# Attention kernel: value products, softmax sums and max-row matmuls gathered into one place per eight units, with the max pass running further ahead

A Trainium2 kernel in raw Bass, reviewed for correctness before it was run.

## The reference

~~~python
import numpy as np
import jax
import jax.numpy as jnp
def _softmax(x, axis=-1):
    return jax.nn.softmax(x, axis=axis)
def _gelu(x):
    return jax.nn.gelu(x, approximate=True)
def _silu(x):
    return jax.nn.silu(x)
def _sigmoid(x):
    return jax.nn.sigmoid(x)
def _layernorm(x, axis=-1, eps=1e-05):
    m = jnp.mean(x, axis=axis, keepdims=True)
    v = jnp.var(x, axis=axis, keepdims=True)
    return (x - m) / jnp.sqrt(v + eps)
def _scatter_add(tgt, idx, src, axis=0):
    return tgt.at[idx].add(src)
def _segment_sum(src, seg, n):
    return jax.ops.segment_sum(src, seg, n)
kernel_name = 'mk_conv_seq_d2_conv_nchw512_r2_a267be'
def setup_inputs(seed: int=0):
    np.random.seed(seed)
    _w = jnp.asarray
    def _rec_inputs():
        import jax
        import jax.numpy as jnp
        _gk = jax.random.key(seed)
        x = -0.0002928 + 1 * jax.random.normal(jax.random.fold_in(_gk, 1), (8, 256, 32, 32), jnp.float32)
        return x
    x = _rec_inputs()
    def _L0_conv_setup():
        import jax, jax.numpy as jnp
        import numpy as np
        B, C, H, W = (8, 256, 32, 32)
        NUM_HEADS = 8
        GROUPS = 32
        EPS = 1e-05
        def _group_norm(x, gamma, beta):
            b, c, h, w = x.shape
            xg = x.reshape(b, GROUPS, c // GROUPS, h, w)
            mean = xg.mean(axis=(2, 3, 4), keepdims=True)
            var = xg.var(axis=(2, 3, 4), keepdims=True)
            xn = ((xg - mean) * jax.lax.rsqrt(var + EPS)).reshape(b, c, h, w)
            return xn * gamma[None, :, None, None] + beta[None, :, None, None]
        key = jax.random.key(seed)
        ks = jax.random.split(key, 6)
        x = jax.random.normal(ks[0], (B, C, H, W), dtype=jnp.float32)
        gamma = jnp.ones((C,), dtype=jnp.float32)
        beta = jnp.zeros((C,), dtype=jnp.float32)
        w_qkv = jax.random.normal(ks[1], (3 * C, C), dtype=jnp.float32) * (1.0 / np.sqrt(C))
        b_qkv = jax.random.normal(ks[2], (3 * C,), dtype=jnp.float32) * 0.01
        w_proj = jax.random.normal(ks[3], (C, C), dtype=jnp.float32) * (0.02 / np.sqrt(C))
        b_proj = jax.random.normal(ks[4], (C,), dtype=jnp.float32) * 0.01
        return {'x': x, 'gamma': gamma, 'beta': beta, 'w_qkv': w_qkv, 'b_qkv': b_qkv, 'w_proj': w_proj, 'b_proj': b_proj}
    _L0_conv_all = _L0_conv_setup()
    _L0_conv_in = {k: v for k, v in _L0_conv_all.items() if k in ('gamma', 'beta', 'w_qkv', 'b_qkv', 'w_proj', 'b_proj')}
    del _L0_conv_all
    def _L1_conv_setup():
        import jax, jax.numpy as jnp
        import numpy as np
        GROUPS = 32
        EPS = 1e-05
        def group_norm(x, w, b):
            B, C, H, W = x.shape
            xg = x.reshape(B, GROUPS, C // GROUPS, H, W)
            mu = xg.mean(axis=(2, 3, 4), keepdims=True)
            var = xg.var(axis=(2, 3, 4), keepdims=True)
            xn = ((xg - mu) / jnp.sqrt(var + EPS)).reshape(B, C, H, W)
            return xn * w[None, :, None, None] + b[None, :, None, None]
        key = jax.random.key(seed)
        ks = jax.random.split(key, 4)
        B, C, H, W = (8, 256, 32, 32)
        x = jax.random.normal(ks[0], (B, C, H, W), dtype=jnp.float32)
        gn_w = jnp.ones((C,), dtype=jnp.float32)
        gn_b = jnp.zeros((C,), dtype=jnp.float32)
        qkv_w = jax.random.normal(ks[1], (3 * C, C), dtype=jnp.float32) * (1.0 / np.sqrt(C))
        proj_w = jax.random.normal(ks[2], (C, C), dtype=jnp.float32) * (1.0 / np.sqrt(C))
        proj_b = jnp.zeros((C,), dtype=jnp.float32)
        return {'x': x, 'gn_w': gn_w, 'gn_b': gn_b, 'qkv_w': qkv_w, 'proj_w': proj_w, 'proj_b': proj_b, 'num_heads': 8}
    _L1_conv_all = _L1_conv_setup()
    _L1_conv_in = {k: v for k, v in _L1_conv_all.items() if k in ('gn_w', 'gn_b', 'qkv_w', 'proj_w', 'proj_b')}
    del _L1_conv_all
    return {'x': x, 'L0_conv_gamma': _L0_conv_in['gamma'], 'L0_conv_beta': _L0_conv_in['beta'], 'L0_conv_w_qkv': _L0_conv_in['w_qkv'], 'L0_conv_b_qkv': _L0_conv_in['b_qkv'], 'L0_conv_w_proj': _L0_conv_in['w_proj'], 'L0_conv_b_proj': _L0_conv_in['b_proj'], 'L1_conv_gn_w': _L1_conv_in['gn_w'], 'L1_conv_gn_b': _L1_conv_in['gn_b'], 'L1_conv_qkv_w': _L1_conv_in['qkv_w'], 'L1_conv_proj_w': _L1_conv_in['proj_w'], 'L1_conv_proj_b': _L1_conv_in['proj_b']}
def reference(x, L0_conv_gamma, L0_conv_beta, L0_conv_w_qkv, L0_conv_b_qkv, L0_conv_w_proj, L0_conv_b_proj, L1_conv_gn_w, L1_conv_gn_b, L1_conv_qkv_w, L1_conv_proj_w, L1_conv_proj_b):
    import jax
    import jax.numpy as jnp
    def _L0_conv_ref(x, gamma, beta, w_qkv, b_qkv, w_proj, b_proj):
        import jax, jax.numpy as jnp
        import numpy as np
        B, C, H, W = (8, 256, 32, 32)
        NUM_HEADS = 8
        GROUPS = 32
        EPS = 1e-05
        def _group_norm(x, gamma, beta):
            b, c, h, w = x.shape
            xg = x.reshape(b, GROUPS, c // GROUPS, h, w)
            mean = xg.mean(axis=(2, 3, 4), keepdims=True)
            var = xg.var(axis=(2, 3, 4), keepdims=True)
            xn = ((xg - mean) * jax.lax.rsqrt(var + EPS)).reshape(b, c, h, w)
            return xn * gamma[None, :, None, None] + beta[None, :, None, None]
        b, c, h, w = x.shape
        nh = NUM_HEADS
        hd = c // nh
        s = h * w
        scale = 1.0 / float(hd) ** 0.25
        xn = _group_norm(x, gamma, beta)
        qkv = jnp.einsum('bchw,oc->bohw', xn, w_qkv) + b_qkv[None, :, None, None]
        qkv = qkv.reshape(b, nh, 3 * hd, s)
        q, k, v = (qkv[:, :, :hd], qkv[:, :, hd:2 * hd], qkv[:, :, 2 * hd:])
        m = jnp.einsum('bhcs,bhct->bhst', q * scale, k * scale)
        m = jax.nn.softmax(m, axis=-1)
        a = jnp.einsum('bhst,bhct->bhcs', m, v)
        a = a.reshape(b, c, h, w)
        out = jnp.einsum('bchw,oc->bohw', a, w_proj) + b_proj[None, :, None, None]
        return x + out
    def _L1_conv_ref(x, gn_w, gn_b, qkv_w, proj_w, proj_b, num_heads):
        import jax, jax.numpy as jnp
        import numpy as np
        GROUPS = 32
        EPS = 1e-05
        def group_norm(x, w, b):
            B, C, H, W = x.shape
            xg = x.reshape(B, GROUPS, C // GROUPS, H, W)
            mu = xg.mean(axis=(2, 3, 4), keepdims=True)
            var = xg.var(axis=(2, 3, 4), keepdims=True)
            xn = ((xg - mu) / jnp.sqrt(var + EPS)).reshape(B, C, H, W)
            return xn * w[None, :, None, None] + b[None, :, None, None]
        B, C, H, W = x.shape
        N = H * W
        head_dim = C // num_heads
        xn = group_norm(x, gn_w, gn_b)
        qkv = jnp.einsum('oc,bcn->bon', qkv_w, xn.reshape(B, C, N))
        qkv = qkv.reshape(B * num_heads, 3 * head_dim, N)
        q, k, v = jnp.split(qkv, 3, axis=1)
        scale = 1.0 / np.sqrt(np.sqrt(head_dim))
        attn = jax.nn.softmax(jnp.einsum('bct,bcs->bts', q * scale, k * scale), axis=-1)
        h = jnp.einsum('bts,bcs->bct', attn, v)
        h = h.reshape(B, C, N)
        out = jnp.einsum('oc,bcn->bon', proj_w, h) + proj_b[None, :, None]
        return out.reshape(B, C, H, W) + x
    def _gn(v, G=32, eps=1e-05):
        B_, C_, H_, W_ = v.shape
        g = v.reshape(B_, G, C_ // G, H_, W_)
        m = jnp.mean(g, axis=(2, 3, 4), keepdims=True)
        s = jnp.var(g, axis=(2, 3, 4), keepdims=True)
        return ((g - m) / jnp.sqrt(s + eps)).reshape(v.shape)
    def _ln_c(v, eps=1e-06):
        m = jnp.mean(v, axis=1, keepdims=True)
        s = jnp.var(v, axis=1, keepdims=True)
        return (v - m) / jnp.sqrt(s + eps)
    def _ln_t(v, eps=1e-05):
        m = jnp.mean(v, axis=-1, keepdims=True)
        s = jnp.var(v, axis=-1, keepdims=True)
        return (v - m) / jnp.sqrt(s + eps)
    def _to_tokens(v):
        B_, C_, H_, W_ = v.shape
        return v.reshape(B_, C_, H_ * W_).transpose(0, 2, 1)
    def _from_tokens(t, like):
        B_, C_, H_, W_ = like.shape
        return t.transpose(0, 2, 1).reshape(B_, C_, H_, W_)
    x = _L0_conv_ref(x, L0_conv_gamma, L0_conv_beta, L0_conv_w_qkv, L0_conv_b_qkv, L0_conv_w_proj, L0_conv_b_proj)
    x = _L1_conv_ref(x, L1_conv_gn_w, L1_conv_gn_b, L1_conv_qkv_w, L1_conv_proj_w, L1_conv_proj_b, 8)
    return x
_drawn_inputs = setup_inputs
def setup_inputs(seed=0):
    import zlib
    import numpy as np
    out = dict(_drawn_inputs(seed))
    spreads = {'L0_conv_gamma': (1.0, 0.6),
     'L0_conv_beta': (0.0, 0.8),
     'L1_conv_gn_w': (1.0, 0.2),
     'L1_conv_gn_b': (0.0, 0.1),
     'L1_conv_proj_b': (0.0, 0.1)}
    factors = {'L0_conv_w_qkv': 8.0,
     'L0_conv_b_qkv': 8.0,
     'L0_conv_w_proj': 8.0,
     'L0_conv_b_proj': 13.403}
    for name, (base, spread) in spreads.items():
        noise = np.random.default_rng([zlib.crc32(name.encode()), seed]).standard_normal(out[name].shape)
        drawn = base * np.exp(spread * noise) if base else spread * noise
        out[name] = jnp.asarray(drawn.astype(out[name].dtype))
    for name, factor in factors.items():
        out[name] = (out[name] * factor).astype(out[name].dtype)
    return out
~~~

## The kernel before

This version passed the check below.

~~~python
from contextlib import ExitStack
import numpy as np
import concourse.bass as bass
from concourse import mybir
F32 = mybir.dt.float32
F32R = mybir.dt.float32r
ALU = mybir.AluOpType
ACT = mybir.ActivationFunctionType
AX = mybir.AxisListType
LAYERS, B, C, S = 2, 8, 256, 1024
HEADS, GROUPS = 8, 32
EPS = 1e-5
HD = C // HEADS
SCALE = float(HD) ** -0.5
P = 128
CT = C // P
HG = HEADS // CT
NT = S // P
HALF = 512
NH = S // HALF
BLOCKS = LAYERS * B
SLOTS = BLOCKS * CT
UNITS = NH * NT * HG
KROWS = 3 * HD
MROW = KROWS
POOLED = 7
ADDS = POOLED - 1
POOLED_LAST = 4
QUARTERS = 2 * NH
STAGE_DMAS = 2 * 3
MAX_BANKS = 3
MAX_GROUP = HG * NH
LEAD = 4
AHEAD = NT * HG + LEAD
LATER = 1
PV_AT = 3
DENSE_AT = 1
SUMS_AT = 10
ROW_AT = 7
DIVIDE_AT = (1, 2, 2, 3)
BREAK_AT = 36
STATS_AT = (23, 26, 28, 33)
GN_AT = 51
NORMALISE_AT = (13, 17, 25, 29)
LOOP_FROM, LOOP_SLOTS = 1, 4
LOOPS = (SLOTS - 4) // LOOP_SLOTS
class Slot:
    def __init__(self, n, j, phase):
        self.n, self.j = n, j
        self.g = phase % 2
        self.qk = phase % 2
        self.v = (phase // 2) % 2
        self.phase = phase
def plain(n):
    return Slot(n, n // 2, n % 4)
def looped(i, k):
    return Slot(LOOP_SLOTS * i + LOOP_FROM + k, 2 * i + (LOOP_FROM + k) // 2, (LOOP_FROM + k) % 4)
def run_slots(eng, slot):
    slot(plain(0), first=True)
    with eng.Fori(0, LOOPS) as i:
        for k in range(LOOP_SLOTS):
            slot(looped(i, k))
    for n in range(LOOP_FROM + LOOPS * LOOP_SLOTS, SLOTS):
        slot(plain(n), has_next=n + 1 < SLOTS, has_second=n + 2 < SLOTS, has_third=n + 3 < SLOTS)
def max_unit_at(n, u):
    w = AHEAD + u
    return (n, w) if w < UNITS else (n + 1, w - UNITS)
def max_row_at(n, u):
    e = (AHEAD + u - ROW_AT) // MAX_GROUP
    return (n, e) if e < NT else (n + 1, e - NT)
def max_bank(u):
    if u < BREAK_AT:
        return u % MAX_BANKS
    return 1 if u == BREAK_AT else (u - 1) % MAX_BANKS
def attention_layers(nc, x, w_qkv, w_proj, pars, bias_v, bias_proj, ident_in, group_in, out):
    nc.disable_value_cache = True
    ctx = ExitStack()
    with ctx:
        def sb(name, shape, dt=F32):
            return ctx.enter_context(nc.sbuf_tensor(name, shape, dt))
        def bank(name):
            return ctx.enter_context(nc.psum_tensor(name, [P, HALF], F32))
        def sem(name):
            return ctx.enter_context(nc.semaphore(name))
        between = nc.dram_tensor("between", [B, CT, P, S], F32).ap()
        wq = sb("wq", [P, CT, 3 * C])
        wp = sb("wp", [P, CT, C])
        bv = sb("bv", [P, HALF])
        par = sb("par", [P, 2, 8])
        bp = sb("bp", [P, CT])
        ident = sb("ident", [P, P])
        group = sb("group", [P, P])
        ones = sb("ones", [P, HD])
        eps = sb("eps", [P, CT])
        neg_half = sb("neg_half", [P, CT])
        xn = [sb(f"xn{b}", [P, CT, S]) for b in range(2)]
        stats = sb("stats", [P, CT, NH, 6])
        mv = sb("mv", [P, CT, QUARTERS, 2])
        sq4 = sb("sq4", [P, CT, QUARTERS])
        channel_mv = sb("channel_mv", [P, CT, 2])
        inv_count = sb("inv_count", [P, CT, QUARTERS])
        sq = sb("sq", [P, CT])
        gm = sb("gm", [P, CT, 2])
        var = sb("var", [P, CT])
        rstd = sb("rstd", [P, CT])
        gn_a = sb("gn_a", [P, CT])
        gn_c = sb("gn_c", [P, CT])
        stage = {w: sb("stage_" + w, [P, S], F32R) for w in ("qh", "ql", "kh", "kl")}
        qs = [sb(f"qs{b}", [P, HG, S], F32R) for b in range(2)]
        ks = [sb(f"ks{b}", [P, HG, S], F32R) for b in range(2)]
        v = [sb(f"v{b}", [P, NT, C]) for b in range(2)]
        pt = [sb(f"pt{b}", [P, HG, HALF]) for b in range(4)]
        acc = [sb(f"acc{b}", [P, HG, HALF]) for b in range(NH)]
        raw_max = sb("raw_max", [P, 2, NT // NH, NH])
        neg_max = sb("neg_max", [P, 2, NT // NH])
        raw = sb("raw", [P, HALF])
        turned = sb("turned", [P, HALF])
        rden = sb("rden", [P, HALF // HD])
        att = sb("att", [P, CT, S])
        res = sb("res", [P, CT * NH, HALF])
        ps_t = [bank(f"ps_t{b}") for b in range(2)]
        ps_m = [bank(f"ps_m{b}") for b in range(MAX_BANKS)]
        ps_v = bank("ps_v")
        ps_d = bank("ps_d")
        ps_a = bank("ps_a")
        loaded = sem("constants_loaded")
        weights = sem("weights_loaded")
        wproj_loaded = sem("wproj_loaded")
        x_loaded = sem("x_loaded")
        res_loaded = sem("res_loaded")
        stored = sem("stored")
        staged = [sem(f"staged_head{h}") for h in range(HG)]
        constants_set = sem("constants_set")
        ones_row_set = sem("ones_row_set")
        bn_done = sem("bn_done")
        mv_done = sem("mv_done")
        mv_summed = sem("mv_summed")
        gm_ready = sem("gm_ready")
        gm_done = sem("gm_done")
        gn_step = sem("gn_step")
        xn_done = sem("xn_done")
        qk_ready = sem("qk_ready")
        qkh_done = sem("qkh_done")
        qkl_done = sem("qkl_done")
        v_ready = sem("v_ready")
        v_done = sem("v_done")
        proj_ready = sem("proj_ready")
        proj_done = sem("proj_done")
        sm_ready = sem("sm_ready")
        max_done = sem("max_done")
        neg_done = sem("neg_done")
        mrow_ready = sem("mrow_ready")
        mrow_done = sem("mrow_done")
        st_ready = sem("st_ready")
        exp_done = sem("exp_done")
        pv_done = sem("pv_done")
        pool_added = sem("pool_added")
        sum_ready = sem("sum_ready")
        raw_done = sem("raw_done")
        divide_step = sem("divide_step")
        norm_done = sem("norm_done")
        start_banks = [ps_d] + ps_m
        block = ctx.enter_context(nc.Block())
        @block.sync
        def _(sp):
            def load_block(layer, src, image, parity):
                for ct in range(CT):
                    sp.dma_start(xn[parity][:, ct, :], src[image, ct]).then_inc(x_loaded, 16)
                sp.dma_start(par[:, parity, :], pars[layer]).then_inc(x_loaded, 16)
            def load_weights(layer):
                sp.dma_start(wq[:, :, :], w_qkv[layer]).then_inc(weights, 16)
                sp.dma_start(bv[:, :], bias_v[layer]).then_inc(weights, 16)
            def load_residual(layer, src, image):
                for ct in range(CT):
                    sp.dma_start(res[:, NH * ct:NH * ct + NH, :],
                                 src[image, ct].rearrange("p (h s) -> p h s", h=NH)).then_inc(res_loaded, 16)
                sp.dma_start(bp[:, :], bias_proj[layer]).then_inc(res_loaded, 16)
            def store_block(dst, j, image):
                for piece in range(CT * NH):
                    sp.wait_ge(proj_done, CT * NH * j + piece + 1)
                    h, ct = piece // CT, piece % CT
                    sp.dma_start(dst[image, ct][:, h * HALF:(h + 1) * HALF],
                                 res[:, NH * ct + h, :]).then_inc(stored, 16)
            def stage_slot(n, b):
                sp.wait_ge(qkl_done, 4 * n + 4)
                for h in range(HG):
                    for dst, parts in ((ks[b], ("kh", "kl", "kh")), (qs[b], ("qh", "qh", "ql"))):
                        for r, part in enumerate(parts):
                            sp.dma_start(dst[HD * r:HD * (r + 1), h, :].bitcast(F32),
                                         stage[part][HD * h:HD * (h + 1), :].bitcast(F32)).then_inc(staged[h], 16)
            load_block(0, x, 0, 0)
            sp.dma_start(group[:, :], group_in).then_inc(loaded, 16)
            sp.dma_start(ident[:, :], ident_in).then_inc(loaded, 16)
            load_weights(0)
            sp.wait_ge(x_loaded, 48)
            load_block(0, x, 1, 1)
            sp.dma_start(wp[:, :, :], w_proj[0]).then_inc(wproj_loaded, 16)
            stage_slot(0, 0)
            stage_slot(1, 1)
            def body(i, next_layer, done_layer):
                nsrc = x if next_layer == 0 else between
                dsrc, ddst = (x, between) if done_layer == 0 else (between, out)
                for k in range(LOOP_SLOTS):
                    s = looped(i, k)
                    if isinstance(i, int) and s.n == 2 * B - 2:
                        sp.wait_ge(qk_ready, 4 * 2 * B)
                        sp.wait_ge(v_done, 4 * B)
                        load_weights(1)
                        sp.wait_ge(weights, 64)
                    if s.g == 1:
                        sp.wait_ge(qkl_done, 4 * (2 * s.j + 2))
                        load_block(next_layer, nsrc, s.j + 2 - B * next_layer, s.v)
                    sp.wait_ge(st_ready, UNITS * s.n)
                    stage_slot(s.n + 1, 1 - s.qk)
                    if s.g == 1:
                        if not (isinstance(s.j, int) and s.j == 0):
                            sp.wait_ge(stored, 16 * CT * NH * s.j)
                        load_residual(done_layer, dsrc, s.j - B * done_layer)
                        continue
                    store_block(ddst, s.j - 1, s.j - 1 - B * done_layer)
                    if isinstance(i, int) and s.j == B:
                        sp.dma_start(wp[:, :, :], w_proj[1]).then_inc(wproj_loaded, 16)
                        sp.wait_ge(wproj_loaded, 32)
            turn = B // 2 - 1
            body(0, 0, 0)
            with sp.Fori(1, turn) as i:
                body(i, 0, 0)
            body(turn, 1, 0)
            with sp.Fori(turn + 1, LOOPS) as i:
                body(i, 1, 1)
            for n in range(LOOP_FROM + LOOPS * LOOP_SLOTS, SLOTS):
                s = plain(n)
                if n + 1 < SLOTS:
                    sp.wait_ge(st_ready, UNITS * n)
                    stage_slot(n + 1, 1 - s.qk)
                if s.g == 1:
                    sp.wait_ge(stored, 16 * CT * NH * s.j)
                    load_residual(1, between, s.j - B)
                else:
                    store_block(out, s.j - 1, s.j - 1 - B)
            store_block(out, BLOCKS - 1, B - 1)
            sp.wait_ge(stored, 16 * CT * NH * BLOCKS)
        @block.tensor
        def _(pe):
            def aux_free(mrows, sums, stats_done=None):
                if not (isinstance(mrows, int) and mrows == 0):
                    pe.wait_ge(mrow_done, mrows)
                if not (isinstance(sums, int) and sums == 0):
                    pe.wait_ge(norm_done, sums)
                if stats_done is not None:
                    pe.wait_ge(gm_done, stats_done)
            def scores_t(s, u):
                hf, t, h = u // (NT * HG), u // HG % NT, u % HG
                if not (isinstance(s.n, int) and UNITS * s.n + u < 2):
                    pe.wait_ge(exp_done, UNITS * s.n + u - 1)
                if t == 0:
                    pe.wait_ge(mrow_done, NT * s.n + HG * hf + h + 1)
                pe.matmul(ps_t[u % 2][:, :], ks[s.qk][0:KROWS + 1, h, t * P:(t + 1) * P],
                          qs[s.qk][0:KROWS + 1, h, hf * HALF:(hf + 1) * HALF],
                          start=True, stop=True).then_inc(st_ready, 1)
            def scores_for_max(slot_n, slot_qk, u):
                n, w = max_unit_at(slot_n, u)
                b = slot_qk if w >= AHEAD else 1 - slot_qk
                hf, h, t, kf = w // (NT * HG), w // MAX_GROUP % HG, w // NH % (NT // NH), w % NH
                if w % MAX_GROUP == 0 and hf == 0:
                    pe.wait_ge(staged[h], 16 * STAGE_DMAS * (n + 1))
                back = next(k for k in range(1, UNITS) if max_bank((u - k) % UNITS) == max_bank(u))
                if not isinstance(n, int) or UNITS * n + w >= back:
                    pe.wait_ge(max_done, UNITS * n + w - back + 1)
                c = hf * HALF + t * P
                pe.matmul(ps_m[max_bank(u)][:, :], qs[b][0:KROWS, h, c:c + P],
                          ks[b][0:KROWS, h, kf * HALF:(kf + 1) * HALF],
                          start=True, stop=True).then_inc(sm_ready, 1)
            def max_rows(n, e, sums, stats_done=None):
                pe.wait_ge(neg_done, NT * n + e + 1)
                aux_free(NT * n + e, sums, stats_done)
                for t in range(NT // NH):
                    mm = pe.matmul(ps_a[MROW:MROW + 1, t * P:(t + 1) * P], neg_max[:, e % 2, t:t + 1],
                                   ident[:, :], start=True, stop=True)
                mm.then_inc(mrow_ready, 1)
            def weighted_values(s, hf, t):
                half = NH * s.n + hf
                pe.wait_ge(exp_done, HG * (NT * half + t + 1))
                if t == 0:
                    if not (isinstance(half, int) and half == 0):
                        pe.wait_ge(raw_done, half)
                    if hf == 0:
                        pe.wait_ge(v_done, 4 * s.j + 4)
                for h in range(HG):
                    c = (s.g * HG + h) * HD
                    mm = pe.matmul(ps_v[HD * h:HD * (h + 1), :], v[s.v][:, t, c:c + HD],
                                   pt[t % 4][:, h, :], start=(t == 0), stop=(t == NT - 1))
                mm.then_inc(pv_done, 1)
            def sums(s, hf, mrows, pooled=POOLED):
                half = NH * s.n + hf
                pe.wait_ge(pool_added, ADDS * half + pooled - 1)
                aux_free(mrows, half)
                tiles = [pt[t % 4] for t in range(pooled, NT)] + [acc[hf]]
                for k, tile in enumerate(tiles):
                    for h in range(HG):
                        mm = pe.matmul(ps_a[HD * h:HD * (h + 1), :], ones[:, :], tile[:, h, :],
                                       start=(k == 0), stop=(k == len(tiles) - 1))
                mm.then_inc(sum_ready, 1)
            def project_qk(g, parity, r, kt, bank=ps_d):
                which, hf = r // NH, r % NH
                c = which * C + g * P
                mm = pe.matmul(bank[:, :], wq[:, kt, c:c + P], xn[parity][:, kt, hf * HALF:(hf + 1) * HALF],
                               start=(kt == 0), stop=(kt == CT - 1))
                if kt == CT - 1:
                    mm.then_inc(qk_ready, 1)
            def project_v(parity, r, t, bank=ps_d):
                for kt in range(CT):
                    mm = pe.matmul(bank[:, t * C:(t + 1) * C], xn[parity][:, kt, (2 * r + t) * P:(2 * r + t + 1) * P],
                                   wq[:, kt, 2 * C:3 * C], start=(kt == 0), stop=(kt == CT - 1))
                if t == 1:
                    mm.then_inc(v_ready, 1)
            def project_out(piece, kt):
                hf, ct = piece // CT, piece % CT
                mm = pe.matmul(ps_d[:, :], wp[:, kt, ct * P:(ct + 1) * P],
                               att[:, kt, hf * HALF:(hf + 1) * HALF], start=(kt == 0), stop=(kt == CT - 1))
                if kt == CT - 1:
                    mm.then_inc(proj_ready, 1)
            def group_stats(j, mrows, nsums):
                pe.wait_ge(mv_summed, j + 1)
                aux_free(mrows, nsums)
                mm = pe.matmul(ps_a[:, 0:2 * CT], group[:, :], channel_mv[:, :, :], start=True, stop=True)
                mm.then_inc(gm_ready, 1)
            def dense(s, u, first, has_next, has_second):
                step = u // HG
                r, part = step // 2 % 4, step % 2
                if step < UNITS // HG // 2:
                    if s.g == 0 and not first:
                        if part == 0:
                            if r == 0:
                                pe.wait_ge(qkl_done, 4 * (s.n + 1) + 4)
                            else:
                                pe.wait_ge(proj_done, 4 * (s.j - 1) + r)
                            pe.wait_ge(norm_done, NH * s.n - 1 + r // CT)
                        project_out(r, part)
                    if s.g == 1 and has_second:
                        if part == 0:
                            if r == 0:
                                pe.wait_ge(qkl_done, 4 * (s.n + 1) + 4)
                            else:
                                pe.wait_ge(v_done, 4 * (s.j + 1) + r)
                        project_v(1 - s.v, r, part)
                elif has_second:
                    if part == 0:
                        if r:
                            pe.wait_ge(qkl_done, 4 * (s.n + 2) + r)
                        elif s.g == 1:
                            pe.wait_ge(v_done, 4 * (s.j + 1) + 4)
                        else:
                            pe.wait_ge(xn_done, CT * NH * (s.j + 2))
                            if not first:
                                pe.wait_ge(proj_done, 4 * s.j)
                    project_qk(s.g, 1 - s.v, r, part)
                elif not has_next and step >= LAST_OUT:
                    piece, part = (step - LAST_OUT) // 2, (step - LAST_OUT) % 2
                    if part == 0:
                        pe.wait_ge(proj_done, 4 * s.j + piece)
                        pe.wait_ge(norm_done, NH * s.n + 1)
                    project_out(piece, part)
            def slot(s, first=False, has_next=True, has_second=True, has_third=True):
                prev = None if first else Slot(s.n - 1, s.j - (1 - s.g), (s.phase + 3) % 4)
                sums_before = NH * s.n - (not first)
                rows_before = NT * s.n + HG
                stats_done = None
                for u in range(UNITS):
                    scores_t(s, u)
                    if u % HG == DENSE_AT:
                        dense(s, u, first, has_next, has_second)
                    if has_next or AHEAD + u < UNITS:
                        scores_for_max(s.n, s.qk, u)
                    if u == SUMS_AT and not first:
                        sums(prev, NH - 1, rows_before)
                        sums_before = sums_before + 1
                    if u == SUMS_AT + UNITS // NH:
                        sums(s, 0, rows_before)
                        sums_before = sums_before + 1
                    if u % HG == PV_AT:
                        done = u // HG - 1
                        if done >= 0:
                            weighted_values(s, done // NT, done % NT)
                        elif not first:
                            weighted_values(prev, NH - 1, NT - 1)
                    if u % MAX_GROUP == ROW_AT and (has_next or max_row_at(0, u)[0] == 0):
                        max_rows(*max_row_at(s.n, u), sums_before, stats_done)
                        rows_before, stats_done = rows_before + 1, None
                    if s.g == 1 and has_third and u == GN_AT:
                        group_stats(s.j + 2, rows_before, sums_before)
                        stats_done = s.j + 3
            pe.wait_ge(loaded, 32)
            group_stats(0, 0, 0)
            pe.wait_ge(weights, 32)
            pe.wait_ge(wproj_loaded, 16)
            pe.wait_ge(xn_done, CT * NH)
            for r in range(4):
                for kt in range(CT):
                    project_qk(0, 0, r, kt, start_banks[r])
            for r in range(4):
                pe.wait_ge(qkl_done, r + 1)
                for t in range(2):
                    project_v(0, r, t, start_banks[r])
            group_stats(1, 0, 0)
            pe.wait_ge(v_done, 4)
            pe.wait_ge(ones_row_set, 2)
            for w in range(AHEAD):
                scores_for_max(-1, 1, w - AHEAD + UNITS)
                if w % MAX_GROUP == 0 and w // MAX_GROUP < 4:
                    r = w // MAX_GROUP
                    if r:
                        pe.wait_ge(qkl_done, 4 + r)
                    for kt in range(CT):
                        project_qk(1, 0, r, kt)
                if w % MAX_GROUP == 3 and w > MAX_GROUP:
                    max_rows(0, w // MAX_GROUP - 1, 0, 2)
            run_slots(pe, slot)
            last = plain(SLOTS - 1)
            weighted_values(last, NH - 1, NT - 1)
            sums(last, NH - 1, NT * SLOTS, POOLED_LAST)
            for piece in range(CT, CT * NH):
                pe.wait_ge(proj_done, 4 * (BLOCKS - 1) + piece)
                if piece == CT:
                    pe.wait_ge(norm_done, NH * SLOTS)
                for kt in range(CT):
                    project_out(piece, kt)
        @block.scalar
        def _(act):
            def exp(s, u):
                half_of, t, h = u // (NT * HG), u // HG % NT, u % HG
                half = NH * s.n + half_of
                started = not (isinstance(half, int) and half == 0 and t < 4)
                if h == 0 and started:
                    act.wait_ge(pv_done, NT * half + t - 3)
                    if t >= 4:
                        act.wait_ge(pool_added, ADDS * half + max(1, t - 4))
                    elif t + 4 < POOLED:
                        act.wait_ge(pool_added, ADDS * (half - 1) + t + 4)
                    else:
                        act.wait_ge(sum_ready, half)
                act.wait_ge(st_ready, UNITS * s.n + u + 1)
                act.activation(pt[t % 4][:, h, :], ps_t[u % 2][:, :], ACT.Exp, scale=SCALE).then_inc(exp_done, 1)
            def max_row(n, b, e):
                hf, h = e // HG, e % HG
                act.wait_ge(mrow_ready, NT * n + e + 1)
                act.activation(qs[b][MROW:MROW + 1, h, hf * HALF:(hf + 1) * HALF], ps_a[MROW:MROW + 1, :],
                               ACT.Identity).then_inc(mrow_done, 1)
            def values_out(half):
                act.wait_ge(pv_done, NT * half + NT)
                if not (isinstance(half, int) and half == 0):
                    act.wait_ge(norm_done, half)
                act.activation(raw[:, :], ps_v[:, :], ACT.Identity).then_inc(raw_done, 1)
            def qk_high(n, g, parity, r, bank=ps_d):
                which, hf = r // NH, r % NH
                if r == 0 and not (isinstance(n, int) and n == 0):
                    for h in range(HG):
                        act.wait_ge(staged[h], 16 * STAGE_DMAS * n)
                act.wait_ge(qk_ready, 4 * n + r + 1)
                dst = stage["qh" if which == 0 else "kh"]
                act.activation(dst[:, hf * HALF:(hf + 1) * HALF], bank[:, :], ACT.Identity,
                               bias=par[:, parity, 4 + 2 * which + g:5 + 2 * which + g]).then_inc(qkh_done, 1)
            def group_stats_out(j):
                act.wait_ge(gm_ready, j + 1)
                act.activation(gm[:, :, :], ps_a[:, 0:2 * CT].rearrange("p (c k) -> p c k", c=CT),
                               ACT.Identity).then_inc(gm_done, 1)
            def normalise(j, parity, part):
                ct, cols = part // NH, slice(part % NH * HALF, (part % NH + 1) * HALF)
                act.wait_ge(gn_step, GN_STEPS * (j + 1))
                act.activation(xn[parity][:, ct, cols], xn[parity][:, ct, cols], ACT.Identity,
                               scale=gn_a[:, ct:ct + 1], bias=gn_c[:, ct:ct + 1]).then_inc(xn_done, 1)
            def slot(s, first=False, has_next=True, has_second=True, has_third=True):
                for u in range(UNITS):
                    exp(s, u)
                    if u == PV_AT + LATER and not first:
                        values_out(NH * s.n - 1)
                    if u == PV_AT + LATER + UNITS // NH:
                        values_out(NH * s.n)
                    if u % MAX_GROUP == ROW_AT and (has_next or max_row_at(0, u)[0] == 0):
                        n, e = max_row_at(s.n, u)
                        max_row(n, s.qk if e >= HG else 1 - s.qk, e)
                    if s.g == 1 and has_third and u == GN_AT + LATER:
                        group_stats_out(s.j + 2)
                    if s.g == 0 and has_second and not first and u in NORMALISE_AT:
                        normalise(s.j + 1, 1 - s.v, NORMALISE_AT.index(u))
                    if has_second and u >= UNITS // 2 and u % (2 * HG) == DENSE_AT + HG + LATER:
                        qk_high(s.n + 2, s.g, 1 - s.v, (u - UNITS // 2) // (2 * HG))
            group_stats_out(0)
            for part in range(CT * NH):
                normalise(0, 0, part)
            for r in range(4):
                qk_high(0, 0, 0, r, start_banks[r])
            group_stats_out(1)
            for part in range(CT * NH):
                normalise(1, 1, part)
            for r in range(4):
                qk_high(1, 1, 0, r)
                if r:
                    max_row(0, 0, r - 1)
            max_row(0, 0, HG - 1)
            run_slots(act, slot)
            values_out(NH * SLOTS - 1)
        @block.vector
        def _(dve):
            def max_unit(slot_n, u):
                n, w = max_unit_at(slot_n, u)
                e, t, kf = w // MAX_GROUP, w // NH % (NT // NH), w % NH
                dve.wait_ge(sm_ready, UNITS * n + w + 1)
                if w % MAX_GROUP == 0 and not (isinstance(n, int) and NT * n + e < 2):
                    dve.wait_ge(neg_done, NT * n + e - 1)
                dve.tensor_reduce(raw_max[:, e % 2, t, kf:kf + 1], ps_m[max_bank(u)][:, :], AX.X, ALU.max)\
                   .then_inc(max_done, 1)
                if w % MAX_GROUP == MAX_GROUP - 1:
                    dve.wait_ge(max_done, UNITS * n + w + 1)
                    if not (isinstance(n, int) and NT * n + e < 2):
                        dve.wait_ge(mrow_ready, NT * n + e - 1)
                    dve.tensor_reduce(neg_max[:, e % 2, :], raw_max[:, e % 2, :, :], AX.X, ALU.max,
                                      negate=True).then_inc(neg_done, 1)
            def qk_low(n, g, parity, r, bank=ps_d):
                which, hf = r // NH, r % NH
                cols = slice(hf * HALF, (hf + 1) * HALF)
                hi, lo = (stage["qh"], stage["ql"]) if which == 0 else (stage["kh"], stage["kl"])
                dve.wait_ge(qkh_done, 4 * n + r + 1)
                dve.scalar_tensor_tensor(out=lo[:, cols], in0=bank[:, :],
                                         scalar=par[:, parity, 4 + 2 * which + g:5 + 2 * which + g],
                                         in1=hi[:, cols].bitcast(F32), op0=ALU.add,
                                         op1=ALU.subtract).then_inc(qkl_done, 1)
            def v_out(j, parity, r, bank=ps_d):
                dve.wait_ge(v_ready, 4 * j + r + 1)
                dve.tensor_tensor(v[parity][:, 2 * r:2 * r + 2, :], bank[:, :].rearrange("p (t c) -> p t c", t=2),
                                  bv[:, :].rearrange("p (t c) -> p t c", t=2), ALU.add).then_inc(v_done, 1)
            def channel_stats(j, parity, part):
                ct, hf = part // NH, part % NH
                if part == 0:
                    dve.wait_ge(x_loaded, 48 * (j + 1))
                dve.bn_stats(stats[:, ct, hf, :], xn[parity][:, ct, hf * HALF:(hf + 1) * HALF]).then_inc(bn_done, 1)
            def add_quarters(j):
                dve.wait_ge(mv_done, MV_STEPS * (j + 1))
                dve.tensor_reduce(channel_mv[:, :, :], mv[:, :, :, :].rearrange("p c q k -> p c k q"),
                                  AX.X, ALU.add).then_inc(mv_summed, 1)
            def divide(half, g, hf, step):
                if step == 0:
                    dve.wait_ge(sum_ready, half + 1)
                    dve.transpose(turned[:, :], ps_a[:, :]).then_inc(divide_step, 1)
                elif step == 1:
                    dve.wait_ge(divide_step, 3 * half + 1)
                    dve.reciprocal(rden[:, :], turned[:, 0:HALF:HD]).then_inc(divide_step, 1)
                elif step == 2:
                    dve.wait_ge(divide_step, 3 * half + 2)
                    dve.transpose(ps_a[:, :], rden[:, :].unsqueeze(2).to_broadcast([P, HALF // HD, HD]))\
                       .then_inc(divide_step, 1)
                else:
                    dve.wait_ge(raw_done, half + 1)
                    dve.wait_ge(divide_step, 3 * half + 3)
                    dve.tensor_tensor(att[:, g, hf * HALF:(hf + 1) * HALF], raw[:, :], ps_a[:, :],
                                      ALU.mult).then_inc(norm_done, 1)
            def project_out(j, piece):
                hf, ct = piece // CT, piece % CT
                if piece == 0:
                    dve.wait_ge(res_loaded, 48 * (j + 1))
                dve.wait_ge(proj_ready, 4 * j + piece + 1)
                r = res[:, NH * ct + hf, :]
                dve.scalar_tensor_tensor(out=r, in0=ps_d[:, :], scalar=bp[:, ct:ct + 1], in1=r,
                                         op0=ALU.add, op1=ALU.add).then_inc(proj_done, 1)
            def slot(s, first=False, has_next=True, has_second=True, has_third=True):
                for u in range(UNITS):
                    if u % (2 * HG) == DENSE_AT + HG + LATER:
                        r = u // (2 * HG) % 4
                        if u < UNITS // 2 and s.g == 0 and not first:
                            project_out(s.j - 1, r)
                        if u < UNITS // 2 and s.g == 1 and has_second:
                            v_out(s.j + 1, 1 - s.v, r)
                        if not has_next and (u - LATER) // HG > LAST_OUT:
                            project_out(s.j, ((u - LATER) // HG - LAST_OUT) // 2)
                    if has_second and u >= UNITS // 2 and u % (2 * HG) == DENSE_AT + HG + 2 * LATER:
                        qk_low(s.n + 2, s.g, 1 - s.v, (u - UNITS // 2) // (2 * HG))
                    if has_next or AHEAD + u < UNITS:
                        max_unit(s.n, u)
                    for step, at in enumerate(DIVIDE_AT):
                        if u == SUMS_AT + at and not first:
                            divide(NH * s.n - 1, 1 - s.g, NH - 1, step)
                        if u == SUMS_AT + UNITS // NH + at:
                            if s.g == 0 and not first and step == len(DIVIDE_AT) - 1:
                                dve.wait_ge(proj_ready, 4 * s.j)
                            divide(NH * s.n, s.g, 0, step)
                    if s.g == 1 and has_third and u in STATS_AT:
                        channel_stats(s.j + 2, s.v, STATS_AT.index(u))
                    if s.g == 1 and has_third and u == GN_AT - 1:
                        add_quarters(s.j + 2)
            for part in range(CT * NH):
                channel_stats(0, 0, part)
            add_quarters(0)
            for r in range(4):
                qk_low(0, 0, 0, r, start_banks[r])
            dve.wait_ge(weights, 32)
            for r in range(4):
                v_out(0, 0, r, start_banks[r])
            for part in range(CT * NH):
                channel_stats(1, 1, part)
            add_quarters(1)
            for w in range(AHEAD):
                max_unit(-1, w - AHEAD + UNITS)
                if w % MAX_GROUP == 2 and w // MAX_GROUP < 4:
                    qk_low(1, 1, 0, w // MAX_GROUP)
            run_slots(dve, slot)
            for step in range(len(DIVIDE_AT)):
                divide(NH * SLOTS - 1, 1, NH - 1, step)
            for piece in range(CT, CT * NH):
                project_out(BLOCKS - 1, piece)
        @block.gpsimd
        def _(pool):
            def mean_square(j):
                pool.wait_ge(bn_done, CT * NH * (j + 1))
                parts = stats[:, :, :, :].rearrange("p c h (o k) -> p c (h o) k", o=2)
                mean, m2 = parts[:, :, :, 1], parts[:, :, :, 2]
                pool.tensor_tensor(sq4[:, :, :], mean, mean, ALU.mult).then_inc(mv_done, 1)
                pool.tensor_tensor(mv[:, :, :, 1], m2, inv_count[:, :, :], ALU.mult).then_inc(mv_done, 1)
                pool.tensor_copy(mv[:, :, :, 0], mean).then_inc(mv_done, 1)
                pool.wait_ge(mv_done, MV_STEPS * j + 3)
                pool.tensor_tensor(mv[:, :, :, 1], mv[:, :, :, 1], sq4[:, :, :], ALU.add).then_inc(mv_done, 1)
            def scale_and_shift(j, parity):
                pool.wait_ge(gm_done, j + 1)
                step = [0]
                def then(ins):
                    ins.then_inc(gn_step, 1)
                    step[0] += 1
                    pool.wait_ge(gn_step, GN_STEPS * j + step[0])
                then(pool.tensor_tensor(sq[:, :], gm[:, :, 0], gm[:, :, 0], ALU.mult))
                then(pool.tensor_tensor(var[:, :], gm[:, :, 1], sq[:, :], ALU.subtract))
                then(pool.tensor_tensor(var[:, :], var[:, :], eps[:, :], ALU.add))
                then(pool.tensor_tensor(rstd[:, :], var[:, :], neg_half[:, :], ALU.pow))
                then(pool.tensor_tensor(gn_a[:, :], rstd[:, :], par[:, parity, 0:2], ALU.mult))
                then(pool.tensor_tensor(sq[:, :], gm[:, :, 0], gn_a[:, :], ALU.mult))
                then(pool.tensor_tensor(gn_c[:, :], par[:, parity, 2:4], sq[:, :], ALU.subtract))
            def add(half, hf, t):
                pool.wait_ge(exp_done, HG * (NT * half + t + 1))
                if t == 1:
                    if not (isinstance(half, int) and half < NH):
                        pool.wait_ge(sum_ready, half - 1)
                    a = pt[0]
                else:
                    pool.wait_ge(pool_added, ADDS * half + t - 1)
                    a = acc[hf]
                pool.tensor_tensor(acc[hf][:, :, :], a[:, :, :], pt[t % 4][:, :, :], ALU.add).then_inc(pool_added, 1)
            def slot(s, first=False, has_next=True, has_second=True, has_third=True):
                for hf in range(NH):
                    for t in range(1, POOLED if has_next or hf < NH - 1 else POOLED_LAST):
                        add(NH * s.n + hf, hf, t)
                        if s.g == 1 and has_third and hf == 1 and t == 1:
                            mean_square(s.j + 2)
                        if s.g == 1 and has_third and hf == 1 and t == 4:
                            scale_and_shift(s.j + 2, s.v)
            for tile, value in ((ones, 1.0), (neg_half, -0.5), (eps, EPS)):
                pool.memset(tile[:, :], value).then_inc(constants_set, 1)
            pool.memset(inv_count[:, :, :], QUARTERS / S).then_inc(constants_set, 1)
            pool.wait_ge(constants_set, 4)
            mean_square(0)
            scale_and_shift(0, 0)
            for b in range(2):
                pool.memset(ks[b][MROW:MROW + 1, :, :].bitcast(F32), 1.0).then_inc(ones_row_set, 1)
                pool.wait_ge(ones_row_set, b + 1)
            mean_square(1)
            scale_and_shift(1, 1)
            run_slots(pool, slot)
MV_STEPS = 4
GN_STEPS = 7
LAST_OUT = 12
_OUT = (B, C, 32, 32)
def kernel(x, L0_conv_gamma, L0_conv_beta, L0_conv_w_qkv, L0_conv_b_qkv, L0_conv_w_proj, L0_conv_b_proj,
           L1_conv_gn_w, L1_conv_gn_b, L1_conv_qkv_w, L1_conv_proj_w, L1_conv_proj_b):
    import concourse.bacc as bacc
    from concourse.bass_utils import run_bass_kernel_spmd
    def tiles(a):
        return np.ascontiguousarray(a.reshape(CT, P, -1).transpose(1, 0, 2))
    def qkv(w):
        return tiles(w.reshape(HEADS, 3, HD, C).transpose(3, 1, 0, 2).reshape(C, 3 * C))
    def columns(a):
        return a.reshape(CT, P).T
    no_bias = np.zeros(3 * C, np.float32)
    biases = [np.asarray(b).reshape(HEADS, 3, HD).transpose(1, 0, 2).reshape(3, C)
              for b in (L0_conv_b_qkv, no_bias)]
    norms = [(L0_conv_gamma, L0_conv_beta), (L1_conv_gn_w, L1_conv_gn_b)]
    arrays = {
        "x_dram": np.ascontiguousarray(np.asarray(x).reshape(B, CT, P, S)),
        "w_qkv_dram": np.stack([qkv(np.asarray(w)) for w in (L0_conv_w_qkv, L1_conv_qkv_w)]),
        "w_proj_dram": np.stack([tiles(np.asarray(w).T) for w in (L0_conv_w_proj, L1_conv_proj_w)]),
        "pars_dram": np.stack([np.concatenate([columns(np.asarray(a)) for a in (g, b, bias[0], bias[1])], axis=1)
                               for (g, b), bias in zip(norms, biases)]),
        "bias_v_dram": np.stack([np.ascontiguousarray(np.broadcast_to(np.tile(bias[2], HALF // C), (P, HALF)))
                                 for bias in biases]),
        "bias_proj_dram": np.stack([np.ascontiguousarray(columns(np.asarray(b)))
                                    for b in (L0_conv_b_proj, L1_conv_proj_b)]),
        "ident_dram": np.eye(P, dtype=np.float32),
        "group_dram": np.kron(np.eye(P * GROUPS // C), np.full((C // GROUPS,) * 2, GROUPS / C / QUARTERS)).astype(np.float32),
    }
    nc = bacc.Bacc("TRN2", target_bir_lowering=False, num_devices=1)
    args = [nc.dram_tensor(name, a.shape, F32, kind="ExternalInput").ap() for name, a in arrays.items()]
    out = nc.dram_tensor("out_dram", [B, CT, P, S], F32, kind="ExternalOutput").ap()
    attention_layers(nc, *args, out)
    r = run_bass_kernel_spmd(nc, [arrays], core_ids=[0])
    return r.results[0]["out_dram"].reshape(_OUT)
~~~

## The change

The change collects the tensor engine's column-tiled and single-row matmuls (value products, denominator sums, max rows) into one burst every eight units, instead of scattering them over units 3, 7 and 10. Value products are issued two tiles at a time, so the full-array score matmuls run in longer unbroken stretches. The lead of the max pass grows from 4 to 8 units and `ROW_AT` moves with it, so each max row still follows its last reduction by four units. The vector and pool schedules keep their structure.

~~~diff
--- before.py
+++ after.py
@@ -29,15 +29,16 @@
 QUARTERS = 2 * NH
 STAGE_DMAS = 2 * 3
 MAX_BANKS = 3
 MAX_GROUP = HG * NH
-LEAD = 4
+LEAD = 8
 AHEAD = NT * HG + LEAD
 LATER = 1
-PV_AT = 3
+TILED_AT = 3
+PV_TILES = 2
 DENSE_AT = 1
-SUMS_AT = 10
-ROW_AT = 7
+SUMS_AT = 11
+ROW_AT = 11
 DIVIDE_AT = (1, 2, 2, 3)
 BREAK_AT = 36
 STATS_AT = (23, 26, 28, 33)
 GN_AT = 51
@@ -371,23 +372,23 @@
                     if u % HG == DENSE_AT:
                         dense(s, u, first, has_next, has_second)
                     if has_next or AHEAD + u < UNITS:
                         scores_for_max(s.n, s.qk, u)
-                    if u == SUMS_AT and not first:
-                        sums(prev, NH - 1, rows_before)
-                        sums_before = sums_before + 1
-                    if u == SUMS_AT + UNITS // NH:
-                        sums(s, 0, rows_before)
-                        sums_before = sums_before + 1
-                    if u % HG == PV_AT:
-                        done = u // HG - 1
-                        if done >= 0:
-                            weighted_values(s, done // NT, done % NT)
-                        elif not first:
-                            weighted_values(prev, NH - 1, NT - 1)
-                    if u % MAX_GROUP == ROW_AT and (has_next or max_row_at(0, u)[0] == 0):
-                        max_rows(*max_row_at(s.n, u), sums_before, stats_done)
-                        rows_before, stats_done = rows_before + 1, None
+                    if u % MAX_GROUP == TILED_AT:
+                        if u == SUMS_AT and not first:
+                            sums(prev, NH - 1, rows_before)
+                            sums_before = sums_before + 1
+                        if u == SUMS_AT + UNITS // NH:
+                            sums(s, 0, rows_before)
+                            sums_before = sums_before + 1
+                        for done in range(u // HG - PV_TILES, u // HG):
+                            if done >= 0:
+                                weighted_values(s, done // NT, done % NT)
+                            elif not first:
+                                weighted_values(prev, NH - 1, NT + done)
+                        if has_next or max_row_at(0, u)[0] == 0:
+                            max_rows(*max_row_at(s.n, u), sums_before, stats_done)
+                            rows_before, stats_done = rows_before + 1, None
                     if s.g == 1 and has_third and u == GN_AT:
                         group_stats(s.j + 2, rows_before, sums_before)
                         stats_done = s.j + 3
             pe.wait_ge(loaded, 32)
@@ -412,13 +413,14 @@
                     if r:
                         pe.wait_ge(qkl_done, 4 + r)
                     for kt in range(CT):
                         project_qk(1, 0, r, kt)
-                if w % MAX_GROUP == 3 and w > MAX_GROUP:
+                if w % MAX_GROUP == TILED_AT and w > MAX_GROUP:
                     max_rows(0, w // MAX_GROUP - 1, 0, 2)
             run_slots(pe, slot)
             last = plain(SLOTS - 1)
-            weighted_values(last, NH - 1, NT - 1)
+            for t in range(NT - PV_TILES, NT):
+                weighted_values(last, NH - 1, t)
             sums(last, NH - 1, NT * SLOTS, POOLED_LAST)
             for piece in range(CT, CT * NH):
                 pe.wait_ge(proj_done, 4 * (BLOCKS - 1) + piece)
                 if piece == CT:
@@ -471,13 +473,13 @@
                                scale=gn_a[:, ct:ct + 1], bias=gn_c[:, ct:ct + 1]).then_inc(xn_done, 1)
             def slot(s, first=False, has_next=True, has_second=True, has_third=True):
                 for u in range(UNITS):
                     exp(s, u)
-                    if u == PV_AT + LATER and not first:
+                    if u == TILED_AT + LATER and not first:
                         values_out(NH * s.n - 1)
-                    if u == PV_AT + LATER + UNITS // NH:
+                    if u == TILED_AT + LATER + UNITS // NH:
                         values_out(NH * s.n)
-                    if u % MAX_GROUP == ROW_AT and (has_next or max_row_at(0, u)[0] == 0):
+                    if u % MAX_GROUP == TILED_AT and (has_next or max_row_at(0, u)[0] == 0):
                         n, e = max_row_at(s.n, u)
                         max_row(n, s.qk if e >= HG else 1 - s.qk, e)
                     if s.g == 1 and has_third and u == GN_AT + LATER:
                         group_stats_out(s.j + 2)
~~~

## The check

The check is the build for the chip, then a run in the instruction-level simulator with its race detector on. The run must end, and the outputs must be finite and agree with the reference within bounds. The ways it can end:

A. it passes
B. a data race: two accesses to the same memory (SBUF, PSUM or DRAM) that nothing orders, a PSUM bank conflict among them
C. a semaphore race: a wait that different increments can meet, or an increment or clear that is not ordered with a wait and can change what the wait sees
D. deadlock or hang: instructions wait on each other for ever, whether the build finds the cycle, the simulator stops, or the run times out
E. NaN or inf turns up in an output or on the way
F. wrong values: finite, but they differ from the reference by more than the check allows
G. a read of memory that was never written or still holds another tile's data, or an access out of bounds
H. the build refuses the kernel: no space, an operand or instruction that the hardware rules do not allow, or a check of the builder such as low-precision accumulation
I. the chip stops the program with an error

## The review, before the run

**Index arithmetic.** `AHEAD` is now 40. `max_row_at` at u = 3, 11, 19, 27 gives rows 4..7 of slot n. At u = 35, 43, 51, 59 it gives rows 0..3 of slot n+1. `scores_t` needs rows 4..7 from u = 32 and rows 0..3 from the next u = 0, so both sets are early enough. The prologue issues max units w = 0..39 and rows at w = 11, 19, 27, 35, which is four rows and matches `rows_before = NT * s.n + HG`. Safe.

**Max banks.** The wait is `max_done >= UNITS * n + w - back + 1`, in global unit order. The prologue starts at u = 24 on banks 0, 1, 2, so no first use skips a needed wait. Safe.

**Value products.** `range(u // HG - PV_TILES, u // HG)` gives tiles -2,-1 at u = 3, then 0,1 at 11, up to 12,13 at 59. The epilogue does t = 6, 7. Every tile is issued once and in order, so `pv_done` counts hold.

**`pt` reuse.** `exp` at unit 4T waits for the product of tile T-4. That product is issued at unit 4T-5 or earlier and its own wait needs exps only up to unit 4T-13. No cycle.

**`raw` and `ps_v`.** `values_out` at u = 4 and 36 follows the products at u = 3 and 35. The next t = 0 product, at u = 11 or 43, waits on `raw_done`. Safe.

**Staging.** Max units of slot n+1 start at u = 24 and still wait on `staged[h]`. Their buffers are refilled only after `st_ready` shows the previous slot finished. Safe.

**`ps_a`, the shared auxiliary bank.** This deserves the least trust. Max rows, sums and group statistics are all written there, and `divide` reads, rewrites and rereads it. `aux_free` protects it with `pe.wait_ge(norm_done, sums)`.

In the old order, sums were issued at u = 10, the divide ran at DVE units 11, 12, 12, 13, and the next max row came at u = 15. The tensor engine therefore issued units 11..14 before waiting for the divide.

Now sums and a max row fall in the same unit. At u = 43 of slot 0:

- The tensor engine has issued 40 prologue max matmuls plus units 0..43, so `sm_ready` tops out at 84.
- It runs `sums(s, 0, rows_before)` and sets `sums_before` to 1.
- It issues value tiles 8 and 9. Their exp and `raw_done` waits can be met.
- It calls `max_rows(1, 1, 1, None)`, which waits `norm_done >= 1`.

`norm_done` reaches 1 only in step 3 of `divide(0, ...)`. On the vector engine that step runs at u = 43 + 3 = 46, and step 0 runs at u = 44.

In the vector loop, `max_unit(s.n, u)` precedes `divide` in each unit. `max_unit` at u = 44 maps to slot 1, w = 20, and waits `sm_ready >= 64 + 20 + 1 = 85`. The 85th matmul is the tensor engine's `scores_for_max` of unit 44, which lies behind the blocked `max_rows`.

The tensor engine waits for the divide, and the vector engine waits for unit 44 before it may start the divide. ScalarE stops too: its `max_row` at u = 43 waits for `mrow_ready`. No other engine increments `norm_done` or `sm_ready`.

The cycle does not depend on timing. The same arrangement exists at u = 11 of every later slot while max units are still being issued. `DIVIDE_AT` would have to put all divide steps ahead of the next `max_unit`, or the max row would have to come before the sums, or enough units after them, as in the old order.

**Earlier failures.** Slot 0 has no sums at u = 11, so `norm_done` is not waited on there. The prologue waits on `mrow_done`, `neg_done` and `mrow_ready` all close. Operand shapes, dtypes, memory sizes and numerics are untouched. Nothing found would stop the build or trip the race detector first.

Chances: A 2%, B 2%, C 1%, D 92%, E 0.5%, F 1%, G 0.5%, H 0.5%, I 0.5%.

Forecast: D.

## The result

The version deadlocked.

~~~text
DeadlockException: Deadlock detected!
simulate(): machine quiescent with 47 timeline(s) still parked — deadlock:
  core 0 I-11826: parked on SemWait { wait: SyncWait { sync_type: semaphore, id: 129, ant_name: Some("mrow_ready"), wait_mode: sem_ge_imm, wait_value: Some(10), wait_reg: None }, receive_overhead_ns: 8 }
  core 0 I-11829: parked on DeviceAcquire { device: Engine { engine: Activation, component: WAIT_STAGE }, role: OTHER, parts: DeviceParts { mask: 65535, mode: 0 } }
  core 0 I-119: parked on SemWait { wait: SyncWait { sync_type: semaphore, id: 131, ant_name: Some("st_ready"), wait_mode: sem_ge_imm, wait_value: Some(64), wait_reg: None }, receive_overhead_ns: 0 }
  core 0 I-17580: parked on SemWait { wait: SyncWait { sync_type: semaphore, id: 126, ant_name: Some("sm_ready"), wait_mode: sem_ge_imm, wait_value: Some(85), wait_reg: None }, receive_overhead_ns: 7 }
  core 0 I-17582: parked on DeviceAcquire { device: Engine { engine: DVE, component: WAIT_STAGE }, role: OTHER, parts: DeviceParts { mask: 65535, mode: 0 } }
  core 0 I-17584: parked on DeviceAcquire { device: Engine { engine: DVE, component: WAIT_STAGE }, role: OTHER, parts: DeviceParts { mask: 65535, mode: 0 } }
  core 0 I-17586: parked on DeviceAcquire { device: Engine { engine: DVE, component: WAIT_STAGE }, role: OTHER, parts: DeviceParts { mask: 65535, mode: 0 } }
  core 0 I-17588: parked on DeviceAcquire { device: Engine { engine: DVE, component: WAIT_STAGE }, role: OTHER, parts: DeviceParts { mask: 65535, mode: 0 } }
  core 0 I-17590: parked on DeviceAcquire { device: Engine { engine: DVE, component: WAIT_STAGE }, role: OTHER, parts: DeviceParts { mask: 65535, mode: 0 } }
  core 0 I-17592: parked on DeviceAcquire { device: Engine { engine: DVE, component: WAIT_STAGE }, role: OTHER, parts: DeviceParts { mask: 65535, mode: 0 } }
  core 0 I-1763: parked on DeviceAcquire { device: Engine { engine: PE, component: WAIT_STAGE }, role: OTHER, parts: DeviceParts { mask: 65535, mode: 0 } }
  core 0 I-1763: parked on SemWait { wait: SyncWait { sync_type: semaphore, id: 138, ant_name: Some("norm_done"), wait_mode: sem_ge_imm, wait_value: Some(1), wait_reg: None }, receive_overhead_ns: 29 }
  core 0 I-1764: parked on DeviceAcquire { device: Engine { engine: PE, component: WAIT_STAGE }, role: OTHER, parts: DeviceParts { mask: 65535, mode: 0 } }
  core 0 I-1765: parked on DeviceAcquire { device: Engine { engine: PE, component: WAIT_STAGE }, role: OTHER, parts: DeviceParts { mask: 65535, mode: 0 } }
[cut]
~~~

## The repair

A later version passed the same check. Against the failing version:

~~~diff
--- before.py
+++ after.py
@@ -374,20 +374,20 @@
                     if has_next or AHEAD + u < UNITS:
                         scores_for_max(s.n, s.qk, u)
                     if u % MAX_GROUP == TILED_AT:
+                        if has_next or max_row_at(0, u)[0] == 0:
+                            max_rows(*max_row_at(s.n, u), sums_before, stats_done)
+                            rows_before, stats_done = rows_before + 1, None
+                        for done in range(u // HG - PV_TILES, u // HG):
+                            if done >= 0:
+                                weighted_values(s, done // NT, done % NT)
+                            elif not first:
+                                weighted_values(prev, NH - 1, NT + done)
                         if u == SUMS_AT and not first:
                             sums(prev, NH - 1, rows_before)
                             sums_before = sums_before + 1
                         if u == SUMS_AT + UNITS // NH:
                             sums(s, 0, rows_before)
                             sums_before = sums_before + 1
-                        for done in range(u // HG - PV_TILES, u // HG):
-                            if done >= 0:
-                                weighted_values(s, done // NT, done % NT)
-                            elif not first:
-                                weighted_values(prev, NH - 1, NT + done)
-                        if has_next or max_row_at(0, u)[0] == 0:
-                            max_rows(*max_row_at(s.n, u), sums_before, stats_done)
-                            rows_before, stats_done = rows_before + 1, None
                     if s.g == 1 and has_third and u == GN_AT:
                         group_stats(s.j + 2, rows_before, sums_before)
                         stats_done = s.j + 3
~~~

## Which parts matter

Each of these was run through the same check:

- only the part of the repair at lines 377 to 377 (from `if u == SUMS_AT and not first:`) of the failing version: failed with a data race ("PsumBankConflict: PSUM bank conflict (core 0): Activation READ(ps_a) and the earlier PE WRITE(ps_a) both use PSUM bank 7, partitions 96-127, and nothing orders them: the earlier instruction is PE instruction #106 and engine Activation is only synchronized with PE instructions through #102. Two engines may not access one 2048-byte PSUM bank within the same 32-partition quadrant at the same time, reads included and whether or not their bytes overlap (here partitions 96-96 on PE and 96-96 on Activation): the bank is one single-ported RAM per partition and t")
- only the part of the repair at lines 383 to 390 (from `for done in range(u // HG - PV_TILES, u // HG):`) of the failing version: deadlocked, as before

## Why

The fault is the order of three calls inside one unit of the tensor engine's `slot`. In the failing version, `if u % MAX_GROUP == TILED_AT:` runs `sums(...)` first, then the value products, then `max_rows(*max_row_at(s.n, u), sums_before, stats_done)`. The call to `sums` is followed by `sums_before = sums_before + 1`. The max row in the same unit therefore waits in `aux_free`, at `pe.wait_ge(norm_done, sums)`, for a divide of sums that were only just issued.

The first such unit is u = SUMS_AT + UNITS // NH = 43 of slot 0.

Tensor engine, in code order:
1. `scores_for_max` of unit 43. With 40 in the prologue and 44 here, `sm_ready` reaches at most 84.
2. `sums(s, 0, ...)`, then the value products.
3. `max_rows(1, 1, 1, None)`, which needs `norm_done` 1.
4. `scores_for_max` of unit 44, which would make `sm_ready` 85.

Vector engine, in code order:
1. `max_unit` of unit 44, which needs `sm_ready` >= 64 + 20 + 1 = 85.
2. `divide` step 0 at u = 44, steps 1 and 2 at 45, and step 3 at 46. Step 3 is the increment of `norm_done`.

The tensor engine stands at its step 3 waiting for the vector engine's step 2. The vector engine stands at its step 1 waiting for the tensor engine's step 4. The tool shows both: `norm_done` with value 1 and `sm_ready` with value 85.

Two further parked waits are victims. `mrow_ready` 10 is ScalarE's `max_row(1, ...)` for row 1 (8 + 1 + 1). `st_ready` 64 is the sync engine's wait before it stages slot 2.

The repair moves `max_rows` ahead of `sums`. The row at u = 43 is then called with the old `sums_before`, and the first row that needs the new divide comes at u = 51. By then the tensor engine has issued units 44 to 46, so the vector engine can finish the divide. This is a cure: the protection of `ps_a` stays. `rows_before` is raised before `sums`, so `sums` now waits until ScalarE has read the row just written. The repaired version passed.

The part runs do not isolate a smaller cure, because the two parts are the insertion and the deletion of one move.

- The insertion alone leaves two `max_rows` calls per burst. The second asks for the same `mrow_done` as the first, so nothing makes it wait until the first row is read before it writes `ps_a`. Counting matmuls gives 90 in the prologue and 8 in units 0 to 3 of slot 0. The first call is then 99 to 102 and the duplicate 103 to 106, which matches the `#102` and `#106` of the race message.
- The deletion alone removes every `max_rows` and `weighted_values` from `slot`. It deadlocked. Its message is not shown. By the code, ScalarE's row wait at u = 3 of slot 0 could never be met, which would be a different cause.

By reading, moving `weighted_values` plays no part in the cycle. Moving only `max_rows` above `sums` should break the cycle too (not run). The same cycle at u = 11 of later slots was never reached. Whether the larger `LEAD` is safe by itself is shown only together with the repair.

## On a chip

It would very likely hang on a chip as well, since each engine would wait on a semaphore that only later instructions of the other's queue can raise. The Trainium skill's page "TensorE: Matmul & The Clock Gate" says the vector engine's queue is strict FIFO and that matmuls keep program order, and "Debugging Trainium Hangs" lists unsatisfiable semaphore waits as a cause of hangs. No chip run is shown.

## The review in hindsight

The review was right. The deciding step was to put the two engines' code order side by side at u = 43 with real counts: "`sm_ready` tops out at 84", against `max_unit` at u = 44 waiting for 85 ahead of `divide`. The tool reported exactly the predicted values, `norm_done` 1 and `sm_ready` 85, and ScalarE's stop on `mrow_ready` was named too. The review also named the reordering that the later version uses: "or the max row would have to come before the sums".

One small slip did not affect the result. It says that in the old order the tensor engine "issued units 11..14 before waiting for the divide". At u = 15 `scores_for_max` also precedes `max_rows`, so units 11 to 15 were issued.

The claim about u = 11 of later slots follows from the code, but the run stopped before any of them.

## What to carry to other kernels

When calls that were spread over a loop body are gathered into one place, look at every wait whose count an earlier call in that place has just raised. Write down where the other engine's increment sits, and which of the first engine's later instructions that engine must consume before it gets there. If the wait comes before those instructions in code order, the two engines stop for ever, whatever the timing. Here a distance of a few units between the sums and the next max row was a dependency and not only a matter of speed.
